# A change to a kernel

A Trainium2 kernel in raw Bass. Each change is traced through the code before it is run; then its result is given, and at the end why.

## The inputs

From the reference program:

~~~python
kernel_name = 'mk_decoder_preln_d1_seqx_r4_11f102'
~~~

The reference program's inputs, by name, type and shape:

~~~text
x: float32 [32, 256, 256]
ctx_1024: float32 [32, 256, 256]
L0_attn_ln1_w: float32 [256]
L0_attn_ln1_b: float32 [256]
L0_attn_ln2_w: float32 [256]
L0_attn_ln2_b: float32 [256]
L0_attn_att_tmk: float32 [1, 1, 256]
L0_attn_att_tmv: float32 [1, 1, 256]
L0_attn_att_tmr: float32 [1, 1, 256]
L0_attn_time_decay: float32 [256]
L0_attn_time_first: float32 [256]
L0_attn_Wk: float32 [256, 256]
L0_attn_Wv: float32 [256, 256]
L0_attn_Wr: float32 [256, 256]
L0_attn_Wo: float32 [256, 256]
L0_attn_ffn_tmk: float32 [1, 1, 256]
L0_attn_ffn_tmr: float32 [1, 1, 256]
L0_attn_Wkey: float32 [1024, 256]
L0_attn_Wrec: float32 [256, 256]
L0_attn_Wval: float32 [256, 1024]
L0_ffn_U1: float32 [256, 64]
L0_ffn_V1: float32 [64, 1024]
L0_ffn_b1: float32 [1024]
L0_ffn_U2: float32 [1024, 64]
L0_ffn_V2: float32 [64, 256]
L0_ffn_b2: float32 [256]
~~~

## The kernel

This version passes the check below. Parts that the changes do not touch are left out, as marked.

~~~python
from contextlib import ExitStack
import concourse.bass as bass
from concourse import mybir
ALU = mybir.AluOpType
ACT = mybir.ActivationFunctionType
AX = mybir.AxisListType
F32 = mybir.dt.float32
P = 128
C = 256
CH = C // P
T = 256
SEQ = 2
W = SEQ * T
TT = W // P
NH, HD = 16, 16
FF = 1024
FT = FF // P
# ... lines 18 to 24 left out
HB = 4
NB = NH // HB
# ... lines 27 to 32 stand in the diff
        parts.append(("rect", i, at))
        at += HB * (HB * i) * HD
    for r in range(HB):
        parts.append(("row", r, at))
        at += NB * (r + 1) * HD
    return parts, at
def value_parts():
    parts, at = [], 0
    for i in range(NB):
        keys = HB * (i + 1)
# ... lines 43 to 45 left out
def build(nc, x, ctx, vecs, b2, wk, wv, wr, wo, wkey, wrec, wval, u1, v1, u2, v2, out):
# ... lines 47 to 53 left out
    with ExitStack() as stack:
        def sb(name, shape):
            return stack.enter_context(nc.sbuf_tensor(name, shape, F32))
        def sem(name):
            return stack.enter_context(nc.semaphore(name))
        vec = sb("vec", [P, B1_AT + FT])
# ... lines 60 to 67 left out
        w_v2 = sb("w_v2", [P, C])
        ident = sb("ident", [P, P])
        decay = sb("decay", [P, CH])
        decay_row = sb("decay_row", [P, CH, T])
        ceil_col = sb("ceil_col", [P, CH])
# ... lines 73 to 75 left out
        def col(name, f):
            at = VECS.index(name) * CH + f
# ... lines 78 to 85 stand in the diff
        num = sb("num", [P, CH, W])
        x1 = [sb(f"x1_{p}", [P, TT, C]) for p in range(2)]
        n2 = sb("n2", [P, TT, C])
        n4 = n2
        gate_rec = sb("gate_rec", [P, TT, C])
        hidden = sb("hidden", [P, FT, W])
        x2 = [sb(f"x2_{p}", [P, TT, C]) for p in range(2)]
        q = sb("q", [P, TT, C])
        kv_ctx = [sb(f"kv_ctx{p}", [P, TT, C]) for p in range(2)]
        v_dh = sb("v_dh", [P, TT, HD, NH])
        prod = [sb(f"prod{s}", [P, max(S_SIZE, V_SIZE)]) for s in range(3)]
        score = sb("score", [P, TT * NH, NH])
# ... lines 98 to 113 stand in the diff
        bank = [psum[:, n, :] for n in range(8)]
        TR1_BANK = [2, 3]
        K_BANK = [0, 1]
# ... lines 117 to 119 left out
        TR2_BANK = [6, 7]
# ... lines 121 to 127 left out
        Y_BANK = [0, 1]
        x_added = sem("x_added")
# ... lines 130 to 145 stand in the diff
        xk2_done, xr2_done = sem("xk2_done"), sem("xr2_done")
        n4T_done = sem("n4T_done")
        k_mm, v_mm, r_mm = sem("k_mm"), sem("v_mm"), sem("r_mm")
        r_gate = sem("r_gate")
        pp_done, rise_done = sem("pp_done"), sem("rise_done")
        split_done, ceil_done = sem("split_done"), sem("ceil_done")
        e1_exp, e2_exp, rr_exp = sem("e1_exp"), sem("e2_exp"), sem("rr_exp")
        e2v_done, rv_done, num_done, den_done = sem("e2v_done"), sem("rv_done"), sem("num_done"), sem("den_done")
        aa_done, bb_done = sem("aa_done"), sem("bb_done")
        den_ln, den_inv = sem("den_ln"), sem("den_inv")
        gnum_done, rwkv_done = sem("gnum_done"), sem("rwkv_done")
        wo_mm, x1_done = sem("wo_mm"), sem("x1_done")
        rec_mm, key_mm, val_mm = sem("rec_mm"), sem("key_mm"), sem("val_mm")
        rec_gate, relu_done, square_done = sem("rec_gate"), sem("relu_done"), sem("square_done")
        gated_done, x2_done = sem("gated_done"), sem("x2_done")
        s_prod, v_prod, s_sum, v_sum = sem("s_prod"), sem("v_prod"), sem("s_sum"), sem("v_sum")
        top_done, shift_done, prob_done = sem("top_done"), sem("shift_done"), sem("prob_done")
        mass_done, inv_done, v_dh_done = sem("mass_done"), sem("inv_done"), sem("v_dh_done")
        o_norm, x3_done = sem("o_norm"), sem("x3_done")
        u1_mm, v1_mm, down_mm, v2_mm = sem("u1_mm"), sem("v1_mm"), sem("down_mm"), sem("v2_mm")
        pT_done, qT_done, gelu_done = sem("pT_done"), sem("qT_done"), sem("gelu_done")
        y_done = sem("y_done")
        block = stack.enter_context(nc.Block())
        def upto(g, per, k=None):
            return per * g + (per if k is None else k)
        def some(g):
            return not isinstance(g, int) or g > 0
        def drive(eng, fill, step, drain, enter=None):
# ... lines 174 to 179 left out
                step(i + 1, (LOOP[0] + 1) % 2, lambda lag: True)
            for i in range(LOOP[1], LAST):
# ... lines 182 to 189 stand in the diff
            return t[:, SEQ * f:SEQ * f + SEQ, 0:T]
        def pair(t, s):
            return t[:, 2 * s:2 * s + 2, :].rearrange("p t c -> p (t c)")
        x_g = x.rearrange("(g s) (h p) c -> g p (s h) c", s=SEQ, p=P)
        ctx_g = ctx.rearrange("(g s) (h p) c -> g p (s h) c", s=SEQ, p=P)
        out_g = out.rearrange("(g s) (h p) c -> g p (s h) c", s=SEQ, p=P)
        @block.sync
        def _(sp):
            sp.dma_start(vec[:, :], vecs).then_inc(vec_loaded, 16)
# ... lines 199 to 211 left out
            def load_x(g):
                if some(g):
                    sp.wait_ge(n1_done, upto(g - 1, 1))
                    sp.dma_start(x_in[:, :, :], x_g[g]).then_inc(x_loaded, 16)
            def load_ctx(g, par):
# ... lines 217 to 220 left out
                sp.dma_start(kv_ctx[par][:, :, :], ctx_g[g]).then_inc(ctx_loaded, 16)
            def store_out(g, par):
                sp.wait_ge(y_done, upto(g, 2))
                sp.dma_start(out_g[g], x3[par][:, :, :]).then_inc(out_stored, 16)
# ... lines 225 to 234 left out
        def _(pool):
# ... lines 236 to 238 left out
                               base=0, pattern=[[-1, P]], channel_multiplier=1).then_inc(ident_done, 1)
            pool.memset(score[:, :, :], MASKED * float(HD) ** 0.5)
# ... lines 241 to 248 stand in the diff
            pool.memset(eps_col[:, :], EPS).then_inc(const_done, 1)
            pool.wait_ge(const_done, 1)
            def score_products(g, par, t, slot):
                if t == 0:
                    pool.wait_ge(ctx_loaded, 16 * (g + 1))
                    pool.wait_ge(q_done, upto(g, 1))
                qh = q[:, t, :].rearrange("p (h d) -> p h d", h=NH)
                kh = kv_ctx[par][:, t, :].rearrange("p (h d) -> p h d", h=NH)
                qb = q[:, t, :].rearrange("p (b r d) -> p b r d", b=NB, r=HB)
                kb = kv_ctx[par][:, t, :].rearrange("p (b r d) -> p b r d", b=NB, r=HB)
                for kind, n, at in S_PARTS:
# ... lines 260 to 269 left out
                    ins = pool.tensor_tensor(o, a, b, ALU.mult)
                ins.then_inc(s_prod, 1)
# ... lines 272 to 280 left out
            def value_products(g, t, slot):
# ... lines 282 to 286 left out
                for n, keys, at in V_PARTS:
                    shape = [P, HB, HD, keys]
                    o = prod[slot][:, at:at + HB * HD * keys].rearrange("p (a d b) -> p a d b", a=HB, d=HD)
                    ins = pool.tensor_tensor(
                        o, ph[:, HB * n:HB * n + HB, 0:keys].unsqueeze(2).to_broadcast(shape),
                        vh[:, :, 0:keys].unsqueeze(1).to_broadcast(shape), ALU.mult)
                ins.then_inc(v_prod, 1)
            def add_x(g, par):
                pool.wait_ge(n2_done, upto(g, 1))
# ... lines 296 to 298 left out
                pool.dma_start(x1[par][:, :, :], x_g[g], accum_op=ALU.add).then_inc(x_added, 16)
            def divide_num(g, f):
                pool.wait_ge(gnum_done, upto(g, 2, f + 1))
                pool.wait_ge(den_inv, upto(g, 2, f + 1))
                pool.tensor_tensor(num[:, f, :], num[:, f, :], rr[:, f, :], ALU.mult).then_inc(rwkv_done, 1)
# ... lines 304 to 367 left out
        def _(act):
# ... lines 369 to 374 left out
            act.wait_ge(vec_loaded, 16)
# ... lines 376 to 409 stand in the diff
                    act.wait_ge(x1_done, upto(g - 2, 2))
                normalise(1, g, n1[par], x_in, n1_done)
            def normalise_2(g, par):
                normalise(2, g, n2, x1[par], n2_done)
            def normalise_3(g, par):
                if some(g):
                    act.wait_ge(s_prod, upto(g - 1, 4))
# ... lines 417 to 454 stand in the diff
            def split_rise(g, f):
                act.wait_ge(rise_done, upto(g, 2, f + 1))
                if some(g):
                    act.wait_ge(bb_done, upto(g - 1, 2, f + 1))
                    act.wait_ge(e2v_done, upto(g - 1, 2, f + 1))
                act.activation(bank[K_BANK[f]], rr[:, f, :], ACT.Relu)
                act.activation(e2[:, f, :], rr[:, f, :], ACT.Relu, scale=-1.0).then_inc(split_done, 1)
# ... lines 462 to 465 left out
            def exp_e2(g, f):
                act.wait_ge(split_done, upto(g, 2, f + 1))
                act.activation(e2[:, f, :], e2[:, f, :], ACT.Exp, scale=-1.0).then_inc(e2_exp, 1)
            def exp_e1(g, f):
                act.wait_ge(split_done, upto(g, 2, f + 1))
                act.activation(bank[K_BANK[f]], bank[K_BANK[f]], ACT.Exp, scale=-1.0).then_inc(e1_exp, 1)
# ... lines 472 to 475 left out
            def ln_den(g, f):
                act.wait_ge(den_done, upto(g, 2, f + 1))
                act.activation(rr[:, f, :], rr[:, f, :], ACT.Ln, scale=2.0).then_inc(den_ln, 1)
            def inverse_den(g, f):
                act.wait_ge(den_ln, upto(g, 2, f + 1))
                act.activation(rr[:, f, :], rr[:, f, :], ACT.Exp, scale=-1.0).then_inc(den_inv, 1)
            def gate_of_rec(g, s):
# ... lines 483 to 485 left out
                act.activation(pair(gate_rec, s), bank[REC_BANK[s]], ACT.Tanh, scale=0.5).then_inc(rec_gate, 1)
            def relu(g, j):
                act.wait_ge(key_mm, upto(g, 8, j + 1))
                act.activation(hidden[:, j, :], bank[KEY_BANK[j]], ACT.Relu).then_inc(relu_done, 1)
# ... lines 490 to 492 left out
            def values_by_dim(g, par):
# ... lines 494 to 496 left out
                act.activation(v_dh[:, :, :, :], kv_ctx[par][:, :, :].rearrange("p t (h d) -> p t d h", h=NH),
                               ACT.Copy).then_inc(v_dh_done, 1)
# ... lines 499 to 503 left out
            def copy_n4T(g, f):
# ... lines 505 to 507 left out
                act.activation(n4T[:, f, :], bank[TR4_BANK[f]], ACT.Copy).then_inc(n4T_done, 1)
# ... lines 509 to 513 left out
            def both_halves(j):
                lo, hi = LOW_BANK[j // 2], HIGH_BANK[j // 2]
                at = (W // 2) * (j % 2)
# ... lines 517 to 520 left out
            def gelu(g, j):
                act.wait_ge(v1_mm, upto(g, 4, j // 2 + 1))
                act.activation(seqs(hidden, j), both_halves(j), ACT.Gelu_apprx_tanh,
                               bias=vec[:, B1_AT + j:B1_AT + j + 1]).then_inc(gelu_done, 1)
# ... lines 525 to 529 left out
            def step(i, p, on):
# ... lines 531 to 582 left out
                if on(3):
# ... lines 584 to 588 left out
                    square(i - 3, 5)
# ... lines 590 to 616 stand in the diff
                if on(2):
# ... lines 618 to 663 left out
                if on(4):
                    if on(3):
                        act.wait_ge(tr2_mm, upto(i - 3, 2))
# ... lines 667 to 689 left out
                if on(2):
                    if on(4):
                        act.wait_ge(tr4_mm, upto(i - 4, 2))
                    elif on(3):
                        act.wait_ge(tr2_mm, upto(i - 3, 2))
# ... lines 695 to 697 left out
                    gate_of_r(i - 1, 1)
# ... lines 699 to 717 stand in the diff
                        act.wait_ge(val_mm, upto(i - 3, 9, 2))
# ... lines 719 to 735 left out
                if on(4):
# ... lines 737 to 739 left out
                    elif on(5):
# ... lines 741 to 749 stand in the diff
                        act.wait_ge(val_mm, upto(i - 3, 9, 6))
# ... lines 751 to 783 left out
                if on(4):
# ... lines 785 to 791 stand in the diff
        def _(pe):
            pe.wait_ge(ident_done, 2)
            pe.wait_ge(const_done, 1)
            def feature_major(to, f, w, src, done):
                for fi in range(CH):
                    mm = pe.matmul(to[:, :], w[:, fi, P * f:P * f + P], src[:, fi, :],
                                   start=(fi == 0), stop=(fi == CH - 1))
                mm.then_inc(done, 1)
            def token_major(to, s, src, w, done):
# ... lines 801 to 805 left out
                mm.then_inc(done, 1)
            def transposes(to, f, src, done):
                for t in range(TT):
                    mm = pe.transpose(to[:, P * t:P * t + P], src[:, t, P * f:P * f + P], ident[:, :])
                mm.then_inc(done, 1)
            def transpose_1(g, par, f):
                pe.wait_ge(n1_done, upto(g, 1))
                transposes(bank[TR1_BANK[f]], f, n1[par], tr1_mm)
            def project_k(g, f):
                if not some(g):
                    pe.wait_ge(att_w_loaded, 16 * 3)
                pe.wait_ge(xk_done, upto(g, 2))
                feature_major(bank[K_BANK[f]], f, w_k, xk, k_mm)
            def project_v(g, f):
                pe.wait_ge(xv_done, upto(g, 2))
                feature_major(bank[V_BANK[f]], f, w_v, xv, v_mm)
            def project_r(g, f):
                pe.wait_ge(xr_done, upto(g, 2))
# ... lines 824 to 829 left out
            def transpose_2(g, f):
                pe.wait_ge(n2_done, upto(g, 1))
                transposes(bank[TR2_BANK[f]], f, n2, tr2_mm)
            def project_rec(g, s):
                pe.wait_ge(xr2_done, upto(g, 2))
                token_major(bank[REC_BANK[s]], s, xr, w_rec, rec_mm)
            def project_key(g, j):
                pe.wait_ge(xk2_done, upto(g, 2))
# ... lines 838 to 865 left out
            def project_v1(g, jj):
                pe.wait_ge(pT_done, upto(g, 1))
                for j in (2 * jj, 2 * jj + 1):
                    at = (W // 2) * (j % 2)
# ... lines 870 to 894 left out
            def step(i, p, on):
# ... lines 896 to 967 left out
                if on(1):
# ... lines 969 to 973 left out
                        pe.wait_ge(rv_done, upto(i - 2, 2))
# ... lines 975 to 981 stand in the diff
                    project_val_first(i - 3, 1)
# ... lines 983 to 989 left out
                if on(1):
# ... lines 991 to 995 left out
                        pe.wait_ge(gnum_done, upto(i - 2, 2, 1))
# ... lines 997 to 1003 stand in the diff
                    project_val_last(i - 3, 0)
# ... lines 1005 to 1019 left out
                if on(2):
                    if on(3):
                        pe.wait_ge(x2_done, upto(i - 3, 2, 1))
# ... lines 1023 to 1029 stand in the diff
                        pe.wait_ge(gelu_done, upto(i - 5, 8, 6))
                    elif on(2):
                        pe.wait_ge(rv_done, upto(i - 2, 2, 1))
                    project_v(i - 1, 0)
                if on(2):
                    if on(3):
                        pe.wait_ge(x2_done, upto(i - 3, 2))
# ... lines 1037 to 1043 stand in the diff
                        pe.wait_ge(gelu_done, upto(i - 5, 8, 6))
                    elif on(2):
# ... lines 1046 to 1091 left out
                if on(2):
                    if on(2):
                        pe.wait_ge(x1_done, upto(i - 2, 2, 1))
# ... lines 1095 to 1097 left out
                if on(4):
                    if on(1):
                        pe.wait_ge(rv_done, upto(i - 1, 2, 1))
                    elif on(3):
                        pe.wait_ge(relu_done, upto(i - 3, 8, 5))
                    elif on(5):
                        pe.wait_ge(gelu_done, upto(i - 5, 8, 6))
                    if on(4):
                        pe.wait_ge(pT_done, upto(i - 4, 1))
                    elif on(1):
                        pe.wait_ge(rv_done, upto(i - 1, 2))
                    elif on(3):
                        pe.wait_ge(relu_done, upto(i - 3, 8, 6))
                    elif on(5):
                        pe.wait_ge(gelu_done, upto(i - 5, 8, 6))
                    project_v1(i - 4, 0)
                if on(2):
                    if on(2):
                        pe.wait_ge(x1_done, upto(i - 2, 2))
# ... lines 1117 to 1223 left out
        def _(dve):
            dve.wait_ge(decay_exp, 1)
            dve.tensor_scalar(decay[:, :], decay[:, :], -1.0, None, ALU.mult).then_inc(decay_done, 1)
            dve.memset(decay_row[:, :, :], 1.0).then_inc(decay_done, 1)
            dve.wait_ge(decay_done, 2)
            for f in range(CH):
                dve.tensor_scalar(decay_row[:, f, :], decay_row[:, f, :], decay[:, f:f + 1], None, ALU.mult)\
                    .then_inc(decay_done, 1)
            dve.wait_ge(vec_loaded, 16)
            first = VECS.index("time_first") * CH
            dve.tensor_tensor(ceil_col[:, :], vec[:, first:first + CH], decay[:, :], ALU.add).then_inc(decay_done, 1)
            dve.wait_ge(decay_done, 5)
            dve.tensor_scalar(ceil_col[:, :], ceil_col[:, :], -1.0, GAP, ALU.mult, ALU.add).then_inc(decay_done, 1)
# ... lines 1237 to 1244 stand in the diff
                ins.then_inc(stats_read[n], 1)
# ... lines 1246 to 1278 stand in the diff
            def mean_2(g):
                mean_of(2, g, 2)
            def stats_3(g, par, s):
                dve.wait_ge(x2_done, upto(g, 2, s + 1))
                stats_of(3, x2[par], (2 * s, 2 * s + 1))
            def mean_3(g):
                mean_of(3, g, 2)
            def stats_4(g, par, s):
                dve.wait_ge(x3_done, upto(g, 2, s + 1))
# ... lines 1288 to 1313 stand in the diff
                    ins = dve.tensor_tensor_scan(pp[:, SEQ * f + s, 1:T + 1], decay_row[:, f, :],
                                                 bank[K_BANK[f]][:, T * s:T * s + T], START, ALU.add, ALU.max)
                ins.then_inc(pp_done, 1)
            def rise(g, f):
                dve.wait_ge(pp_done, upto(g, 2, f + 1))
                if some(g):
                    dve.wait_ge(rwkv_done, upto(g - 1, 2, f + 1))
                k = by_seq(K_BANK[f])
                dve.scalar_tensor_tensor(out=seqs(rr, f), in0=k, scalar=decay[:, f:f + 1],
                                         in1=before(pp, f), op0=ALU.subtract, op1=ALU.subtract)\
                    .then_inc(rise_done, 1)
            def weigh_token(g, f):
# ... lines 1326 to 1329 left out
                dve.tensor_tensor(num[:, f, :], e2[:, f, :], bank[V_BANK[f]], ALU.mult).then_inc(e2v_done, 1)
            def weigh_bonus(g, f):
# ... lines 1332 to 1334 left out
                dve.tensor_tensor(num[:, f, :], rr[:, f, :], bank[V_BANK[f]], ALU.mult).then_inc(rv_done, 1)
            def scan_bb(g, f):
# ... lines 1337 to 1340 left out
                for s in range(SEQ):
                    cols = slice(T * s, T * s + T)
                    ins = dve.tensor_tensor_scan(bb[:, SEQ * f + s, 1:T + 1], bank[K_BANK[f]][:, cols],
                                                 e2[:, f, cols], 0.0, ALU.mult, ALU.add)
                ins.then_inc(bb_done, 1)
            def scan_aa(g, f):
# ... lines 1347 to 1350 left out
                for s in range(SEQ):
                    cols = slice(T * s, T * s + T)
                    ins = dve.tensor_tensor_scan(aa[:, SEQ * f + s, 1:T + 1], bank[K_BANK[f]][:, cols],
                                                 num[:, f, cols], 0.0, ALU.mult, ALU.add)
                ins.then_inc(aa_done, 1)
            def gate_num(g, f):
                dve.wait_ge(r_gate, upto(g, 2, f + 1))
                dve.wait_ge(num_done, upto(g, 2, f + 1))
                dve.scalar_tensor_tensor(out=num[:, f, :], in0=bank[R_BANK[f]], scalar=1.0,
                                         in1=num[:, f, :], op0=ALU.add, op1=ALU.mult).then_inc(gnum_done, 1)
            def first_residual(g, par, s):
                dve.wait_ge(wo_mm, upto(g, 2, s + 1))
                dve.wait_ge(back_done, upto(g, 1))
                if some(g - 1):
                    dve.wait_ge(x2_done, upto(g - 2, 2, s + 1))
                for t in (2 * s, 2 * s + 1):
                    ins = dve.scalar_tensor_tensor(
                        out=x1[par][:, t, :], in0=n1[par][:, t, :], scalar=back[par][:, t:t + 1],
                        in1=bank[O_BANK[s]][:, C * (t % 2):C * (t % 2) + C], op0=ALU.mult, op1=ALU.add)
                ins.then_inc(x1_done, 1)
            def gate_values(g, s):
# ... lines 1372 to 1374 left out
                dve.scalar_tensor_tensor(out=b, in0=pair(gate_rec, s), scalar=1.0, in1=b,
                                         op0=ALU.add, op1=ALU.mult).then_inc(gated_done, 1)
            def second_residual(g, par, s):
                dve.wait_ge(gated_done, upto(g, 2, s + 1))
                dve.wait_ge(x_added, 16 * (g + 1))
                if some(g - 1):
                    dve.wait_ge(x3_done, upto(g - 2, 2, s + 1))
                dve.scalar_tensor_tensor(out=pair(x2[par], s), in0=bank[VAL_BANK[s]], scalar=0.5,
                                         in1=pair(x1[par], s), op0=ALU.mult, op1=ALU.add).then_inc(x2_done, 1)
# ... lines 1384 to 1388 left out
            def sum_scores(g, t, slot):
# ... lines 1390 to 1393 left out
                for kind, n, at in S_PARTS:
# ... lines 1395 to 1400 left out
                    src = prod[slot][:, at:at + m * k * HD].rearrange("p (a b d) -> p a b d", a=m, b=k)
                    ins = dve.tensor_reduce(o, src, AX.X, ALU.add)
                ins.then_inc(s_sum, 1)
            def top_scores(g, s):
# ... lines 1405 to 1408 left out
                dve.tensor_reduce(top[:, rows], score[:, rows, :], AX.X, ALU.max).then_inc(top_done, 1)
            def sum_mass(g, s):
                rows = slice(2 * NH * s, 2 * NH * s + 2 * NH)
                dve.wait_ge(prob_done, upto(g, 2, s + 1))
                dve.tensor_reduce(mass[:, rows], prob[:, rows, :], AX.X, ALU.add).then_inc(mass_done, 1)
            def inverse_mass(g, s):
                rows = slice(2 * NH * s, 2 * NH * s + 2 * NH)
                dve.wait_ge(mass_done, upto(g, 2, s + 1))
                dve.reciprocal(mass[:, rows], mass[:, rows]).then_inc(inv_done, 1)
            def sum_values(g, t, slot):
                dve.wait_ge(v_prod, upto(g, 4, t + 1))
                if t == 0 and some(g):
                    dve.wait_ge(x3_done, upto(g - 1, 2))
                if t == 2:
                    dve.wait_ge(x3_done, upto(g, 2, 1))
# ... lines 1424 to 1434 stand in the diff
                    .then_inc(o_norm, 1)
            def third_residual(g, par, s):
# ... lines 1437 to 1443 stand in the diff
                if s == 0 and some(g):
                    dve.wait_ge(out_stored, 16 * g)
                dve.tensor_tensor(pair(x3[par], s), bank[Y_BANK[s]], pair(x3[par], s), ALU.add).then_inc(y_done, 1)
            def step(i, p, on):
# ... lines 1448 to 1454 left out
                if on(4):
                    third_residual(i - 4, p, 0)
# ... lines 1457 to 1470 stand in the diff
                    scan_pp(i - 1, 0)
# ... lines 1472 to 1483 left out
                    mean_3(i - 3)
# ... lines 1485 to 1490 stand in the diff
                if on(0):
# ... lines 1492 to 1494 left out
                if on(4):
# ... lines 1496 to 1502 stand in the diff
                    stats_2(i - 2, p, 0)
# ... lines 1504 to 1526 left out
                if on(1):
# ... lines 1528 to 1547 stand in the diff
                    last_residual(i - 4, p, 1)
# ... lines 1549 to 1583 left out
~~~

## The check

Each version is built for the chip and then run in the instruction-level simulator with its race detector on. The run must end, and the outputs must be finite and agree with the reference within bounds. A version can fail by a data race, a semaphore race, a deadlock, NaN or inf, wrong values, a read of memory that it has not written, or a refusal by the build. The simulator fills memory that was never written with NaN and refuses most reads of bytes that still belong to an earlier tile.

## Change 1, to the kernel above

~~~diff
--- before.py
+++ after.py
@@ -27,6 +27,8 @@
 VECS = ["ln1_w", "ln1_b", "ln2_w", "ln2_b", "att_tmk", "att_tmv", "att_tmr", "time_decay",
         "time_first", "ffn_tmk", "ffn_tmr"]
 B1_AT = len(VECS) * CH
+MIXES = [("att_tmk", "ln1"), ("att_tmv", "ln1"), ("att_tmr", "ln1"), ("ffn_tmk", "ln2"), ("ffn_tmr", "ln2")]
+SUM_BANK = 5
 def score_parts():
     parts, at = [], 0
     for i in range(1, NB):
@@ -78,8 +80,8 @@
             return vec[:, at:at + 1]
         x_in = sb("x_in", [P, TT, C])
         n1 = [sb(f"n1_{p}", [P, TT, C]) for p in range(2)]
-        other = sb("other", [P, B1_AT])
-        h1, h2 = (sb(n, [P, CH * SEQ, T + 1]) for n in ("h1", "h2"))
+        now_w, before_w = (sb(n, [P, len(MIXES) * CH]) for n in ("now_w", "before_w"))
+        lone = sb("lone", [P, len(MIXES) * CH, SEQ])
         xk, xv, xr = (sb(n, [P, CH, W]) for n in ("xk", "xv", "xr"))
         pp, aa, bb = (sb(n, [P, CH * SEQ, T + 1]) for n in ("pp", "aa", "bb"))
         e2, rr = (sb(n, [P, CH, W]) for n in ("e2", "rr"))
@@ -98,16 +100,14 @@
         prob = sb("prob", [P, TT * NH, NH])
         top = sb("top", [P, TT * NH])
         mass = sb("mass", [P, TT * NH])
-        o_sum = sb("o_sum", [P, 2 * C])
         x3 = [sb(f"x3_{p}", [P, TT, C]) for p in range(2)]
         n4T = sb("n4T", [P, CH, W])
         pT, qT = (sb(n, [P, W // 2]) for n in ("pT", "qT"))
         stat = {n: sb(f"stat{n}", [P, TT, 6]) for n in (1, 2, 3, 4)}
-        mv = {n: sb(f"mv{n}", [P, TT, 2]) for n in (1, 2, 3, 4)}
+        mv = {n: sb(f"mv{n}", [P, TT, 3]) for n in (1, 2, 3, 4)}
         lnv = {n: sb(f"lnv{n}", [P, TT]) for n in (1, 2, 3, 4)}
-        rstd = {n: sb(f"rstd{n}", [P, TT]) for n in (1, 2, 3, 4)}
         shift = {n: sb(f"shift{n}", [P, TT]) for n in (1, 2, 3, 4)}
-        lnc, ln_ratio = sb("lnc", [P, TT]), sb("ln_ratio", [P, TT])
+        lnc, ratio = sb("lnc", [P, TT]), sb("ratio", [P, TT, 2])
         waited = sb("waited", [P, 4])
         back = [sb(f"back{p}", [P, TT]) for p in range(2)]
         psum = stack.enter_context(nc.psum_tensor("psum", [P, 8, 512], F32))
@@ -130,16 +130,16 @@
         x_loaded, ctx_loaded, out_stored = sem("x_loaded"), sem("ctx_loaded"), sem("out_stored")
         vec_loaded, att_w_loaded, rest_w_loaded = sem("vec_loaded"), sem("att_w_loaded"), sem("rest_w_loaded")
         ident_done, const_done, decay_exp, decay_done = sem("ident_done"), sem("const_done"), sem("decay_exp"), sem("decay_done")
-        other_done, pad_done = sem("other_done"), sem("pad_done")
+        coef_done, minus_done = sem("coef_done"), sem("minus_done")
         stats_read = {n: sem(f"stats_read{n}") for n in (1, 2, 3, 4)}
         mean_var = {n: sem(f"mean_var{n}") for n in (1, 2, 3, 4)}
         ln_done = {n: sem(f"ln_done{n}") for n in (1, 2, 3, 4)}
         rstd_done = {n: sem(f"rstd_done{n}") for n in (1, 2, 3, 4)}
         shift_ready = {n: sem(f"shift_ready{n}") for n in (1, 2, 3, 4)}
-        back_done = sem("back_done")
+        ratio_done, back_done = sem("ratio_done"), sem("back_done")
         n1_done, n2_done, q_done, n4_done = sem("n1_done"), sem("n2_done"), sem("q_done"), sem("n4_done")
+        normalised = {1: n1_done, 2: n2_done, 3: q_done, 4: n4_done}
         tr1_mm, tr2_mm, tr4_mm = sem("tr1_mm"), sem("tr2_mm"), sem("tr4_mm")
-        h1_done, h2_done = sem("h1_done"), sem("h2_done")
         ak_done, av_done, ar_done = sem("ak_done"), sem("av_done"), sem("ar_done")
         gk_done, gr_done = sem("gk_done"), sem("gr_done")
         xk_done, xv_done, xr_done = sem("xk_done"), sem("xv_done"), sem("xr_done")
@@ -182,8 +182,6 @@
                 drain(i, i % 2, lambda lag, i=i: 0 <= i - lag < NG)
         def seqs(t, f):
             return t[:, f, :].rearrange("p (s t) -> p s t", s=SEQ)
-        def now(t, f):
-            return t[:, SEQ * f:SEQ * f + SEQ, 1:T + 1]
         def by_seq(b):
             return psum[:, b, :].rearrange("p (s t) -> p s t", s=SEQ)
         def before(t, f):
@@ -241,8 +239,6 @@
             pool.memset(pp[:, :, 0:1], START)
             pool.memset(aa[:, :, 0:1], 0.0)
             pool.memset(bb[:, :, 0:1], 0.0)
-            pool.memset(h1[:, :, 0:1], 0.0)
-            pool.memset(h2[:, :, 0:1], 0.0)
             pool.memset(ones[:, :], 1.0)
             pool.memset(eps2_col[:, :], EPS * EPS)
             pool.memset(gap_col[:, :], GAP)
@@ -376,34 +372,32 @@
             at = VECS.index("time_decay") * CH
             act.activation(decay[:, :], vec[:, at:at + CH], ACT.Exp).then_inc(decay_exp, 1)
             act.wait_ge(const_done, 1)
+            act.wait_ge(coef_done, 2 * len(MIXES) + 1)
             def variance_ln(n, g):
                 act.wait_ge(mean_var[n], upto(g, 1))
                 act.activation(lnv[n][:, :], mv[n][:, :, 1], ACT.Ln, bias=eps_col[:, :]).then_inc(ln_done[n], 1)
             def rstd_of(n, g):
                 act.wait_ge(ln_done[n], upto(g, 1))
-                if some(g):
-                    act.wait_ge(shift_ready[n], upto(g - 1, 1))
-                act.activation(rstd[n][:, :], lnv[n][:, :], ACT.Exp, scale=-0.5).then_inc(rstd_done[n], 1)
+                act.activation(mv[n][:, :, 1], lnv[n][:, :], ACT.Exp, scale=-0.5).then_inc(rstd_done[n], 1)
             def both_ln(g):
                 act.wait_ge(mean_var[1], upto(g, 1))
-                if some(g):
-                    act.wait_ge(shift_ready[1], upto(g - 1, 1))
                 act.activation(lnv[1][:, :], mv[1][:, :, 1], ACT.Ln, bias=eps_col[:, :])
                 act.activation(lnc[:, :], mv[1][:, :, 1], ACT.Ln, bias=eps2_col[:, :], scale=1.0 + EPS)\
                     .then_inc(ln_done[1], 1)
             def both_rstd(g):
                 act.wait_ge(ln_done[1], upto(g, 1))
-                act.activation(rstd[1][:, :], lnc[:, :], ACT.Exp, scale=-0.5).then_inc(rstd_done[1], 1)
-            def scale_back(g, par):
-                act.wait_ge(shift_ready[1], upto(g, 1))
-                if some(g - 1):
-                    act.wait_ge(x1_done, upto(g - 2, 2))
-                act.activation(back[par][:, :], ln_ratio[:, :], ACT.Exp, scale=0.5).then_inc(back_done, 1)
+                act.activation(mv[1][:, :, 1], lnc[:, :], ACT.Exp, scale=-0.5).then_inc(rstd_done[1], 1)
+            def back_ratio(g):
+                act.wait_ge(ln_done[1], upto(g, 1))
+                if some(g):
+                    act.wait_ge(back_done, upto(g - 1, 1))
+                act.activation(ratio[:, :, 0], lnc[:, :], ACT.Exp, scale=0.5)
+                act.activation(ratio[:, :, 1], lnv[1][:, :], ACT.Exp, scale=-0.5).then_inc(ratio_done, 1)
             def normalise(n, g, dst, src, done):
                 act.wait_ge(shift_ready[n], upto(g, 1))
                 for t in range(TT):
                     ins = act.activation(dst[:, t, :], src[:, t, :], ACT.Identity,
-                                         bias=shift[n][:, t:t + 1], scale=rstd[n][:, t:t + 1])
+                                         bias=shift[n][:, t:t + 1], scale=mv[n][:, t, 1:2])
                 ins.then_inc(done, 1)
             def normalise_1(g, par):
                 if some(g - 1):
@@ -417,38 +411,28 @@
                 normalise(3, g, q, x2[par], q_done)
             def normalise_4(g, par):
                 normalise(4, g, n4, x3[par], n4_done)
-            def affine_1(g, f):
+            def share_before(dst, f, src, m):
+                if f == 0:
+                    act.activation(dst[:, :, :].rearrange("p c (s t) -> p c s t", s=SEQ)[:, :, :, 0],
+                                   lone[:, CH * m:CH * m + CH, :], ACT.Copy)
+                norm = MIXES[m][1]
+                return act.activation(seqs(dst, f)[:, :, 1:T], by_seq(src)[:, :, 0:T - 1], ACT.Identity,
+                                      bias=col(norm + "_b", f), scale=before_w[:, CH * m + f:CH * m + f + 1])
+            def att_before_k(g, f):
                 act.wait_ge(tr1_mm, upto(g, 2, f + 1))
-                if some(g):
-                    act.wait_ge(xk_done, upto(g - 1, 2, f + 1))
-                    act.wait_ge(xv_done, upto(g - 1, 2, f + 1))
-                    act.wait_ge(xr_done, upto(g - 1, 2, f + 1))
-                act.activation(now(h1, f), by_seq(TR1_BANK[f]), ACT.Identity,
-                               bias=col("ln1_b", f), scale=col("ln1_w", f)).then_inc(h1_done, 1)
-            def own_share(dst, f, src, name):
-                return act.activation(seqs(dst, f), now(src, f), ACT.Identity, scale=col(name, f))
-            def att_own_k(g, f):
-                act.wait_ge(h1_done, upto(g, 2, f + 1))
-                own_share(xk, f, h1, "att_tmk").then_inc(ak_done, 1)
-            def att_own_v(g, f):
-                act.wait_ge(h1_done, upto(g, 2, f + 1))
-                own_share(xv, f, h1, "att_tmv").then_inc(av_done, 1)
-            def att_own_r(g, f):
-                act.wait_ge(h1_done, upto(g, 2, f + 1))
-                own_share(xr, f, h1, "att_tmr").then_inc(ar_done, 1)
-            def affine_2(g, f):
+                share_before(xk, f, TR1_BANK[f], 0).then_inc(ak_done, 1)
+            def att_before_v(g, f):
+                act.wait_ge(tr1_mm, upto(g, 2, f + 1))
+                share_before(xv, f, TR1_BANK[f], 1).then_inc(av_done, 1)
+            def att_before_r(g, f):
+                act.wait_ge(tr1_mm, upto(g, 2, f + 1))
+                share_before(xr, f, TR1_BANK[f], 2).then_inc(ar_done, 1)
+            def ffn_before_k(g, f):
                 act.wait_ge(tr2_mm, upto(g, 2, f + 1))
-                if some(g):
-                    act.wait_ge(xk2_done, upto(g - 1, 2, f + 1))
-                    act.wait_ge(xr2_done, upto(g - 1, 2, f + 1))
-                act.activation(now(h2, f), by_seq(TR2_BANK[f]), ACT.Identity,
-                               bias=col("ln2_b", f), scale=col("ln2_w", f)).then_inc(h2_done, 1)
-            def ffn_own_k(g, f):
-                act.wait_ge(h2_done, upto(g, 2, f + 1))
-                own_share(xk, f, h2, "ffn_tmk").then_inc(gk_done, 1)
-            def ffn_own_r(g, f):
-                act.wait_ge(h2_done, upto(g, 2, f + 1))
-                own_share(xr, f, h2, "ffn_tmr").then_inc(gr_done, 1)
+                share_before(xk, f, TR2_BANK[f], 3).then_inc(gk_done, 1)
+            def ffn_before_r(g, f):
+                act.wait_ge(tr2_mm, upto(g, 2, f + 1))
+                share_before(xr, f, TR2_BANK[f], 4).then_inc(gr_done, 1)
             def gate_of_r(g, f):
                 act.wait_ge(r_mm, upto(g, 2, f + 1))
                 act.activation(bank[R_BANK[f]], bank[R_BANK[f]], ACT.Tanh, scale=0.5).then_inc(r_gate, 1)
@@ -590,27 +574,24 @@
                     square(i - 3, 6)
                     square(i - 3, 7)
                 if on(1):
-                    affine_1(i - 1, 0)
-                    affine_1(i - 1, 1)
-                if on(1):
                     if on(3):
                         act.wait_ge(key_mm, upto(i - 3, 8))
                     elif on(2):
                         act.wait_ge(k_mm, upto(i - 2, 2))
-                    att_own_k(i - 1, 0)
+                    att_before_k(i - 1, 0)
                 if on(1):
                     if on(2):
                         act.wait_ge(v_mm, upto(i - 2, 2))
-                    att_own_v(i - 1, 0)
+                    att_before_v(i - 1, 0)
                 if on(1):
                     if on(3):
                         act.wait_ge(rec_mm, upto(i - 3, 2))
                     elif on(2):
                         act.wait_ge(r_mm, upto(i - 2, 2))
-                    att_own_r(i - 1, 0)
-                    att_own_k(i - 1, 1)
-                    att_own_v(i - 1, 1)
-                    att_own_r(i - 1, 1)
+                    att_before_r(i - 1, 0)
+                    att_before_k(i - 1, 1)
+                    att_before_v(i - 1, 1)
+                    att_before_r(i - 1, 1)
                 if on(3):
                     use_table(GELU_SET)
                     gate_of_rec(i - 3, 1)
@@ -699,19 +680,17 @@
                 if on(4):
                     copy_pT(i - 4)
                 if on(2):
-                    affine_2(i - 2, 0)
-                if on(2):
                     if on(1):
                         act.wait_ge(k_mm, upto(i - 1, 2))
                     elif on(3):
                         act.wait_ge(key_mm, upto(i - 3, 8))
-                    ffn_own_k(i - 2, 0)
+                    ffn_before_k(i - 2, 0)
                 if on(2):
                     if on(1):
                         act.wait_ge(r_mm, upto(i - 1, 2))
                     elif on(3):
                         act.wait_ge(rec_mm, upto(i - 3, 2))
-                    ffn_own_r(i - 2, 0)
+                    ffn_before_r(i - 2, 0)
                 if on(4):
                     use_table(GELU_SET)
                     if on(3):
@@ -741,9 +720,8 @@
                         act.wait_ge(down_mm, upto(i - 5, 4, 2))
                     gelu(i - 4, 3)
                 if on(2):
-                    affine_2(i - 2, 1)
-                    ffn_own_k(i - 2, 1)
-                    ffn_own_r(i - 2, 1)
+                    ffn_before_k(i - 2, 1)
+                    ffn_before_r(i - 2, 1)
                 if on(4):
                     use_table(GELU_SET)
                     if on(3):
@@ -785,7 +763,7 @@
                     copy_qT(i - 4)
                 if on(0):
                     use_table(EXP_SET)
-                    scale_back(i, p)
+                    back_ratio(i)
                     normalise_1(i, p)
             drive(act, step, step, step, lambda: use_table(EXP_SET))
         @block.tensor
@@ -975,7 +953,8 @@
                     transpose_1(i - 1, 1 - p, 1)
                 if on(3):
                     if on(3):
-                        pe.wait_ge(h2_done, upto(i - 3, 2, 1))
+                        pe.wait_ge(xk2_done, upto(i - 3, 2, 1))
+                        pe.wait_ge(xr2_done, upto(i - 3, 2, 1))
                     elif on(4):
                         pe.wait_ge(x2_done, upto(i - 4, 2, 1))
                     project_val_first(i - 3, 0)
@@ -997,7 +976,8 @@
                     project_k(i - 1, 0)
                 if on(3):
                     if on(3):
-                        pe.wait_ge(h2_done, upto(i - 3, 2))
+                        pe.wait_ge(xk2_done, upto(i - 3, 2))
+                        pe.wait_ge(xr2_done, upto(i - 3, 2))
                     elif on(4):
                         pe.wait_ge(x2_done, upto(i - 4, 2))
                     project_val(i - 3, 2)
@@ -1023,7 +1003,9 @@
                     project_o(i - 2, 0)
                 if on(1):
                     if on(1):
-                        pe.wait_ge(h1_done, upto(i - 1, 2, 1))
+                        pe.wait_ge(xk_done, upto(i - 1, 2, 1))
+                        pe.wait_ge(xv_done, upto(i - 1, 2, 1))
+                        pe.wait_ge(xr_done, upto(i - 1, 2, 1))
                     elif on(3):
                         pe.wait_ge(relu_done, upto(i - 3, 8, 5))
                     elif on(5):
@@ -1037,7 +1019,9 @@
                     project_o(i - 2, 1)
                 if on(1):
                     if on(1):
-                        pe.wait_ge(h1_done, upto(i - 1, 2))
+                        pe.wait_ge(xk_done, upto(i - 1, 2))
+                        pe.wait_ge(xv_done, upto(i - 1, 2))
+                        pe.wait_ge(xr_done, upto(i - 1, 2))
                     elif on(3):
                         pe.wait_ge(relu_done, upto(i - 3, 8, 6))
                     elif on(5):
@@ -1237,8 +1221,23 @@
             dve.wait_ge(decay_done, 6)
             dve.wait_ge(const_done, 1)
             dve.wait_ge(vec_loaded, 16)
-            dve.tensor_scalar(other[:, :], vec[:, 0:B1_AT], -1.0, 1.0, ALU.mult, ALU.add).then_inc(other_done, 1)
-            dve.wait_ge(other_done, 1)
+            for n in (1, 2, 3, 4):
+                dve.memset(mv[n][:, :, 2:3], -1.0).then_inc(minus_done, 1)
+            def both_cols(name):
+                at = VECS.index(name) * CH
+                return vec[:, at:at + CH]
+            for m, (mix, norm) in enumerate(MIXES):
+                cols = slice(CH * m, CH * m + CH)
+                dve.tensor_tensor(now_w[:, cols], both_cols(mix), both_cols(norm + "_w"), ALU.mult).then_inc(coef_done, 1)
+                dve.tensor_tensor(lone[:, cols, :], both_cols(mix).unsqueeze(2).to_broadcast([P, CH, SEQ]),
+                                  both_cols(norm + "_b").unsqueeze(2).to_broadcast([P, CH, SEQ]), ALU.mult)\
+                    .then_inc(coef_done, 1)
+            dve.wait_ge(coef_done, 2 * len(MIXES))
+            for m, (mix, norm) in enumerate(MIXES):
+                cols = slice(CH * m, CH * m + CH)
+                ins = dve.tensor_tensor(before_w[:, cols], both_cols(norm + "_w"), now_w[:, cols], ALU.subtract)
+            ins.then_inc(coef_done, 1)
+            dve.wait_ge(minus_done, 4)
             def stats_of(n, src, tiles):
                 for t in tiles:
                     ins = dve.bn_stats(stat[n][:, t, :], src[:, t, :])
@@ -1246,33 +1245,32 @@
             def mean_of(n, g, parts=1):
                 dve.wait_ge(stats_read[n], upto(g, parts))
                 if some(g):
-                    dve.wait_ge(ln_done[n], upto(g - 1, 1))
+                    dve.wait_ge(normalised[n], upto(g - 1, 1))
                 dve.memset(waited[:, n - 1:n], 0.0)
                 for t in range(TT):
-                    ins = dve.bn_aggr(mv[n][:, t, :], stat[n][:, t, :])
+                    ins = dve.bn_aggr(mv[n][:, t, 0:2], stat[n][:, t, :])
                 ins.then_inc(mean_var[n], 1)
             def stats_1(g):
                 dve.wait_ge(x_loaded, 16 * (g + 1))
                 stats_of(1, x_in, range(TT))
             def mean_1(g):
                 mean_of(1, g)
-            def shift_of(n, g, done):
+            def shift_of(n, g):
                 dve.wait_ge(rstd_done[n], upto(g, 1))
-                if some(g):
-                    dve.wait_ge(done, upto(g - 1, 1))
-                return dve.scalar_tensor_tensor(out=shift[n][:, :], in0=mv[n][:, :, 0], scalar=-1.0,
-                                                in1=rstd[n][:, :], op0=ALU.mult, op1=ALU.mult)
+                dve.tensor_reduce(shift[n][:, :], mv[n][:, :, :], AX.X, ALU.mult).then_inc(shift_ready[n], 1)
             def shift_1(g):
-                if some(g):
-                    dve.wait_ge(back_done, upto(g - 1, 1))
-                shift_of(1, g, n1_done)
-                dve.tensor_tensor(ln_ratio[:, :], lnc[:, :], lnv[1][:, :], ALU.subtract).then_inc(shift_ready[1], 1)
+                shift_of(1, g)
             def shift_2(g):
-                shift_of(2, g, n2_done).then_inc(shift_ready[2], 1)
+                shift_of(2, g)
             def shift_3(g):
-                shift_of(3, g, q_done).then_inc(shift_ready[3], 1)
+                shift_of(3, g)
             def shift_4(g):
-                shift_of(4, g, n4_done).then_inc(shift_ready[4], 1)
+                shift_of(4, g)
+            def scale_back(g, par):
+                dve.wait_ge(ratio_done, upto(g, 1))
+                if some(g - 1):
+                    dve.wait_ge(x1_done, upto(g - 2, 2))
+                dve.tensor_reduce(back[par][:, :], ratio[:, :, :], AX.X, ALU.mult).then_inc(back_done, 1)
             def stats_2(g, par, s):
                 dve.wait_ge(x1_done, upto(g, 2, s + 1))
                 stats_of(2, x1[par], (2 * s, 2 * s + 1))
@@ -1288,26 +1286,31 @@
                 stats_of(4, x3[par], (2 * s, 2 * s + 1))
             def mean_4(g):
                 mean_of(4, g, 2)
-            def add_before(dst, f, src, name):
-                at = VECS.index(name) * CH + f
-                out = seqs(dst, f)
-                return dve.scalar_tensor_tensor(out=out, in0=before(src, f), scalar=other[:, at:at + 1],
-                                                in1=out, op0=ALU.mult, op1=ALU.add)
-            def att_before_k(g, f):
+            def add_now(dst, f, src, m):
+                return dve.scalar_tensor_tensor(out=dst[:, f, :], in0=bank[src], scalar=now_w[:, CH * m + f:CH * m + f + 1],
+                                                in1=dst[:, f, :], op0=ALU.mult, op1=ALU.add)
+            def att_shares(g, f):
                 dve.wait_ge(ak_done, upto(g, 2, f + 1))
-                add_before(xk, f, h1, "att_tmk").then_inc(xk_done, 1)
-            def att_before_v(g, f):
                 dve.wait_ge(av_done, upto(g, 2, f + 1))
-                add_before(xv, f, h1, "att_tmv").then_inc(xv_done, 1)
-            def att_before_r(g, f):
                 dve.wait_ge(ar_done, upto(g, 2, f + 1))
-                add_before(xr, f, h1, "att_tmr").then_inc(xr_done, 1)
-            def ffn_before_k(g, f):
+            def ffn_shares(g, f):
                 dve.wait_ge(gk_done, upto(g, 2, f + 1))
-                add_before(xk, f, h2, "ffn_tmk").then_inc(xk2_done, 1)
-            def ffn_before_r(g, f):
                 dve.wait_ge(gr_done, upto(g, 2, f + 1))
-                add_before(xr, f, h2, "ffn_tmr").then_inc(xr2_done, 1)
+            def att_now_k(g, f):
+                att_shares(g, f)
+                add_now(xk, f, TR1_BANK[f], 0).then_inc(xk_done, 1)
+            def att_now_v(g, f):
+                att_shares(g, f)
+                add_now(xv, f, TR1_BANK[f], 1).then_inc(xv_done, 1)
+            def att_now_r(g, f):
+                att_shares(g, f)
+                add_now(xr, f, TR1_BANK[f], 2).then_inc(xr_done, 1)
+            def ffn_now_k(g, f):
+                ffn_shares(g, f)
+                add_now(xk, f, TR2_BANK[f], 3).then_inc(xk2_done, 1)
+            def ffn_now_r(g, f):
+                ffn_shares(g, f)
+                add_now(xr, f, TR2_BANK[f], 4).then_inc(xr2_done, 1)
             def scan_pp(g, f):
                 dve.wait_ge(k_mm, upto(g, 2, f + 1))
                 for s in range(SEQ):
@@ -1424,11 +1427,11 @@
                 for n, keys, at in V_PARTS:
                     src = prod[slot][:, at:at + HB * HD * keys].rearrange("p (a b) -> p a b", b=keys)
                     row = C * (t % 2) + HB * HD * n
-                    ins = dve.tensor_reduce(o_sum[:, row:row + HB * HD], src, AX.X, ALU.add)
+                    ins = dve.tensor_reduce(bank[SUM_BANK][:, row:row + HB * HD], src, AX.X, ALU.add)
                 ins.then_inc(v_sum, 1)
             def over_mass(g, s):
                 rows = slice(2 * NH * s, 2 * NH * s + 2 * NH)
-                o = o_sum[:, :].rearrange("p (h d) -> p h d", d=HD)
+                o = bank[SUM_BANK].rearrange("p (h d) -> p h d", d=HD)
                 dve.wait_ge(v_sum, upto(g, 4, 2 * s + 2))
                 dve.wait_ge(inv_done, upto(g, 2, s + 1))
                 dve.tensor_tensor(o, o, mass[:, rows].unsqueeze(2).to_broadcast([P, 2 * NH, HD]), ALU.mult)\
@@ -1437,7 +1440,7 @@
                 dve.wait_ge(o_norm, upto(g, 2, s + 1))
                 if some(g - 1):
                     dve.wait_ge(out_stored, 16 * (g - 1))
-                dve.tensor_tensor(pair(x3[par], s), o_sum[:, :], pair(x2[par], s), ALU.add).then_inc(x3_done, 1)
+                dve.tensor_tensor(pair(x3[par], s), bank[SUM_BANK], pair(x2[par], s), ALU.add).then_inc(x3_done, 1)
             def last_residual(g, par, s):
                 dve.wait_ge(v2_mm, upto(g, 1))
                 dve.wait_ge(n4_done, upto(g, 1))
@@ -1457,14 +1460,14 @@
                     stats_4(i - 4, p, 0)
                     sum_values(i - 4, 2, 0)
                 if on(1):
-                    att_before_k(i - 1, 0)
-                    att_before_k(i - 1, 1)
-                    att_before_v(i - 1, 0)
+                    att_now_k(i - 1, 0)
+                    att_now_k(i - 1, 1)
+                    att_now_v(i - 1, 0)
                 if on(3):
                     gate_values(i - 3, 0)
                 if on(1):
-                    att_before_v(i - 1, 1)
-                    att_before_r(i - 1, 0)
+                    att_now_v(i - 1, 1)
+                    att_now_r(i - 1, 0)
                 if on(3):
                     second_residual(i - 3, 1 - p, 0)
                 if on(1):
@@ -1485,6 +1488,7 @@
                 if on(1):
                     scan_pp(i - 1, 1)
                 if on(2):
+                    scale_back(i - 2, p)
                     first_residual(i - 2, p, 0)
                 if on(1):
                     rise(i - 1, 1)
@@ -1496,7 +1500,7 @@
                     third_residual(i - 4, p, 1)
                     stats_4(i - 4, p, 1)
                 if on(1):
-                    att_before_r(i - 1, 1)
+                    att_now_r(i - 1, 1)
                 if on(4):
                     mean_4(i - 4)
                 if on(2):
@@ -1528,20 +1532,20 @@
                     gate_num(i - 1, 0)
                     gate_num(i - 1, 1)
                 if on(2):
-                    ffn_before_k(i - 2, 0)
+                    ffn_now_k(i - 2, 0)
                 if on(3):
                     sum_scores(i - 3, 1, 1)
                     top_scores(i - 3, 0)
                 if on(2):
-                    ffn_before_k(i - 2, 1)
+                    ffn_now_k(i - 2, 1)
                 if on(3):
                     sum_scores(i - 3, 2, 2)
                 if on(2):
-                    ffn_before_r(i - 2, 0)
+                    ffn_now_r(i - 2, 0)
                 if on(4):
                     last_residual(i - 4, p, 0)
                 if on(2):
-                    ffn_before_r(i - 2, 1)
+                    ffn_now_r(i - 2, 1)
                 if on(3):
                     sum_scores(i - 3, 3, 0)
                 if on(4):
~~~

### Trace

1. Inventory, in diff order.
   - Constants: `MIXES` and `SUM_BANK = 5` are added.
   - Buffers: `other`, `h1`, `h2`, `o_sum`, `rstd` and `ln_ratio` go. `now_w`, `before_w`, `lone` and `ratio` arrive, and `mv` grows to 3 columns.
   - Semaphores: `coef_done`, `minus_done`, `ratio_done` and the dict `normalised` arrive. `other_done`, `pad_done`, `h1_done` and `h2_done` go.
   - Helper `now` and the Pool memsets of `h1`/`h2` go.
   - Scalar engine: rstd goes to `mv[..., 1]`, `back_ratio` replaces `scale_back`, the affine and own shares become `share_before`, and the step calls change to match.
   - PE: waits on `h1_done`/`h2_done` become waits on `xk_done`, `xv_done`, `xr_done`, `xk2_done` and `xr2_done`.
   - Vector engine: coefficient setup, `mean_of` waiting on `normalised`, `shift_of` as a product reduce, the new `scale_back`, `add_now`, and sums in bank 5.
   - Vector step: `scale_back(i - 2, p)` before `first_residual`, with the calls renamed.

2. Space. `h1` and `h2` held 4·257 floats each per partition, 8224 bytes for both, and `o_sum` held 2048. The new buffers are 10, 10, 20 and 8 floats. The total shrinks.

3. Setup counts. The first loop increments `coef_done` 2·5 = 10 times, and the `before_w` loop adds 1, making 11. The scalar engine waits for `2 * len(MIXES) + 1` = 11. The subtractions read `now_w` after a wait for 10. The four -1.0 memsets bring `minus_done` to 4, and the Vector engine waits for 4. Is there a setup cycle? `decay_exp` is issued before the scalar engine's new wait, and `const_done` comes from Pool. No printed line closes a cycle there.

4. Mix algebra. The old mix was m·h(t) + (1−m)·h(t−1) with h = w·x + b. The new bias b enters once through `share_before`, x(t−1) takes w(1−m) = w − w·m = `before_w`, and x(t) takes `now_w` = m·w. For t = 0 the previous h was 0, so the constant is m·b, which is `lone`. The first column is written for both f when f is 0, and columns 1 to 255 by the per-f call. The values agree.

5. Bank sharing in the mix. `att_before_*` reads bank 2 or 3 on the scalar engine, and `add_now` reads it on the Vector engine. Could they collide? `att_shares` waits on `ak_done`, `av_done` and `ar_done` up to the same f, so every scalar read of that bank is complete. The ffn side waits on `gk_done` and `gr_done`. Before the PE reuses the banks for values or `project_v`, it now waits on all mixes that read them. The waits removed with `affine_*` protected `h1` and `h2`, which no longer exist.

6. Statistics. `shift_of` multiplies mean, rstd and −1 over three columns, giving −mean·rstd. Its input holds the mean from `bn_aggr`, rstd ordered by `rstd_done[n]`, and −1 ordered by `minus_done`. `mean_of` now waits on the normalise of g−1, which itself followed `shift_ready` of g−1. The previous readers of `mv` are therefore past. For n = 1, `back_ratio` reads `lnc` and `lnv` on the scalar queue before the next `both_ln` writes them.

7. The scale back. ratio[...,0] = exp(0.5·lnc) and ratio[...,1] = exp(−0.5·lnv). Their product equals the old exp(0.5·(lnc − lnv)), so the value is right. `ratio` is a single buffer, so its writer waits for the reader:
   `if some(g): act.wait_ge(back_done, upto(g - 1, 1))`.
   `upto(g - 1, 1)` is (g−1)+1 = g, which means `scale_back` of groups 0 to g−1 have all finished. Where does each one run?

8. Placement by hand. The scalar step i ends with `back_ratio(i)` then `normalise_1(i, p)`. The Vector step i calls `scale_back(i - 2, p)`, so group g's call sits in Vector step g+2.
   - Scalar step 0: `back_ratio(0)` has no wait on `back_done`; `ratio_done` becomes 1.
   - Scalar step 1: `att_before_k(0, 0)` and the rest run, then `back_ratio(1)` waits for `back_done` ≥ 1.
   - The first increment of `back_done` is `scale_back(0, 0)`, in Vector step 2.

9. Can Vector step 2 reach that call? Ahead of it in the same `step` stands `if on(1): att_now_k(i - 1, 0)`, that is `att_now_k(1, 0)`. It calls `att_shares(1, 0)`, which waits `ak_done` ≥ upto(1, 2, 1) = 3. Group 0 supplies only 2. The third increment comes from `att_before_k(1, 0)`, called in scalar step 2, after `back_ratio(1)` on the same instruction stream. That stream is held at `back_done` ≥ 1.
   The cycle is: `back_ratio(1)` needs `scale_back(0)`; `scale_back(0)` stands behind `att_now_k(1, 0)`; that needs `att_before_k(1, 0)`; that stands behind `back_ratio(1)`.

10. Could something break the cycle? Each engine has one instruction stream with its own program counter, so a blocked wait cannot be overtaken by later code on that engine. The omitted lines are unchanged by the diff, and the new Vector `scale_back` has just the one added call. The old `scale_back` on the scalar engine waited for `shift_ready[1]` of g and `x1_done` of g−2, both reachable by then, and `back` has two parities; nothing there required group g−1. The group count is in omitted lines, but steps with lags up to 5 and a loop with all lags on imply more than one group, so `on(0)` at step 1 and `on(1)` at step 2 hold. A middle trip i has the same shape: `back_ratio(i)` needs Vector step i+1, whose head needs scalar step i+1.

11. Remaining places. The SUM_BANK writes are fp32 into PSUM by the Vector engine, which is legal, with one PSUM tensor input each in `over_mass` and `third_residual`. Whether another user of bank 5 overlaps depends on bank lists that are left out. The Trainium skill does not say whether a product reduce is accepted by the builder; its page on the Vector engine only describes `tensor_reduce` rates. `add_now` has one PSUM tensor and one SBUF tensor.

12. Weighing. The cycle is met on every schedule, at the second group, before any output is stored. A bank 5 overlap would be only possible and concerns later stages. The forecast is a deadlock between the scalar and Vector engines over `back_done` and `ak_done`.

Verdict before the run: it deadlocks (chance of passing: 4 in 100).

### Result

The version deadlocked.

~~~text
DeadlockException: Deadlock detected!
simulate(): machine quiescent with 25 timeline(s) still parked — deadlock:
  core 0 I-1235: parked on SemWait { wait: SyncWait { sync_type: semaphore, id: 134, ant_name: Some("back_done"), wait_mode: sem_ge_imm, wait_value: Some(1), wait_reg: None }, receive_overhead_ns: 8 }
  core 0 I-228: parked on SemWait { wait: SyncWait { sync_type: semaphore, id: 171, ant_name: Some("den_inv"), wait_mode: sem_ge_imm, wait_value: Some(1), wait_reg: None }, receive_overhead_ns: 35 }
  core 0 I-3417: parked on SemWait { wait: SyncWait { sync_type: semaphore, id: 135, ant_name: Some("n1_done"), wait_mode: sem_ge_imm, wait_value: Some(2), wait_reg: None }, receive_overhead_ns: 29 }
[cut]
~~~

## Trying a fix

Step 9 holds: I-1235, parked on `back_done` for 1, is `back_ratio(1)`. The list is cut and shows no wait on `ak_done`. A repair must free `ratio` within the same step; calling `scale_back` one step earlier does so, keeping one buffer where a second would also serve.

~~~diff
--- before.py
+++ after.py
@@ -1488,6 +1488,6 @@
                 if on(1):
                     scan_pp(i - 1, 1)
-                if on(2):
-                    scale_back(i - 2, p)
+                    scale_back(i - 1, 1 - p)
+                if on(2):
                     first_residual(i - 2, p, 0)
                 if on(1):
~~~

`scale_back(0)` now runs in Vector step 1, whose head needs only mixes that precede `back_ratio(1)` in scalar step 1. Group i - 1 has parity `1 - p`; its wait on `x1_done` counts residuals of group i - 3, issued a step before, so neither copy of `back` is overwritten early. No count or buffer changes. The remaining risk is a hidden second fault, chiefly the sums in bank 5, whose other users, if any, are left out. Chance of passing: 77 in 100.

The patched version passed the check.

The run confirms that calling `scale_back(i - 1, 1 - p)` one step earlier cures the deadlock; the patched version was not run on a chip. "must free `ratio` within the same step" is false: a second buffer needs no such thing. "needs only mixes" is too narrow: `scan_pp(0, 1)`, ahead of the call, also waits on `k_mm`. Some lines ahead of the call in the Vector step are left out, so the run alone shows that none of them closes another cycle. What is given up is the step of slack between `ratio` and its reader.

## Why change 1 failed

The deciding rule comes from the code and the Trainium skill's architecture page: each engine has its own instruction stream, and semaphores alone link them. Before the change, `shift_1` waited on `back_done` of group g - 1 before rewriting `ln_ratio`, but its reader `scale_back(i, p)` stood at the end of scalar step i of its own group, just ahead of `normalise_1(i, p)`, so that wait closed no cycle. A chip would hang on the failing version as well (not run).

The trace in hindsight. The forecast of a deadlock on `back_done` was right. Steps 8 and 9 decided it, and their counts hold. Step 10 used left-out lines for the group count; the parked wait on `back_done` for group 1 settles that a second group exists. Its "nothing there required group g−1" is false: the old `scale_back` waited on `shift_ready[1]` of g, and `shift_1`, which raises it, waited on `back_done` of g - 1. Step 11 left open the bank 5 sharing and the product form of `tensor_reduce`. Both stand in the patched version, which passed, so the build accepts the product form and the simulator found no fault in either; that settles nothing about the chip. Step 11 is also wrong that the Vector engine page only describes rates of `tensor_reduce`: the page also says why it cannot reduce along the partition axis.

To carry over. When a software-pipelined kernel gains a wait guarding a single buffer, write down the step in which each side runs and what stands ahead of the reader: the wait closes a cycle where the reader stands behind a wait for work that the writer's engine does only after the new wait. A reader called earlier, or two buffers with a wait two groups back, can avoid this.
